# A change to a kernel

A Trainium2 kernel in raw Bass. Each change is traced through the code before it is run; then its result is given, and at the end why.

## The inputs

From the reference program:

~~~python
kernel_name = 'mk_hybrid_d1_jaxref_r8_2d2a67'
~~~

The reference program's inputs, by name, type and shape:

~~~text
L0_attn_a_q: float32 [16, 512, 128]
L0_attn_a_Wq: float32 [128, 128]
L0_attn_a_Wk: float32 [128, 128]
L0_attn_a_Wv: float32 [128, 128]
L0_attn_a_Wo: float32 [128, 128]
L0_attn_a_gamma: float32 [16]
L0_attn_b_norm_weight: float32 [128]
L0_attn_b_Lambda_re: float32 [32]
L0_attn_b_Lambda_im: float32 [32]
L0_attn_b_log_step: float32 [32]
L0_attn_b_B_re: float32 [32, 128]
L0_attn_b_B_im: float32 [32, 128]
L0_attn_b_C_re: float32 [128, 32]
L0_attn_b_C_im: float32 [128, 32]
L0_attn_b_D: float32 [128]
L0_ffn_ln_w: float32 [128]
L0_ffn_ln_b: float32 [128]
L0_ffn_Wqkv: float32 [1536, 128]
L0_ffn_Wout_l: float32 [128, 512]
L0_ffn_rt_q: float32 [1, 128]
L0_ffn_rt_kv: float32 [1, 128]
L0_ffn_gamma: float32 [128]
L0_ffn_Wq: float32 [512, 128]
L0_ffn_Wkv: float32 [1024, 128]
L0_ffn_Wout_h: float32 [128, 512]
L0_ffn_null_kv: float32 [2, 8, 64]
L0_ffn_null_q: float32 [128]
~~~

## The kernel

This version passes the check below. Parts that the changes do not touch are left out, as marked.

~~~python
from contextlib import ExitStack
import numpy as np
import concourse.bass as bass
from concourse import mybir
F32 = mybir.dt.float32
BF16 = mybir.dt.bfloat16
ALU = mybir.AluOpType
ACT = mybir.ActivationFunctionType
AX = mybir.AxisListType.X
P = 128
B, S, E = 16, 512, 128
NT = S // P
T = B * NT
BANK = 512
RH, RD = 16, 8
HEADS = [(u % 4) * 4 + u // 4 for u in range(RH)]
RCOLS = sum(P * (t + 1) for t in range(NT))
RDIAG = [P * t for t in range(NT)]
RREST = [0, 2 * BANK - P, 2 * BANK, BANK]
H, DH, W = 8, 64, 64
HP = H // 2
NQ, NKV = 64, 128
ITERS = 50
FETCH = 9.0 / 8.0
UNITS = 2 * NT
HU = H // 2
NP = 32
HALF_PI = float(np.float32(np.pi / 2))
TURN = 2 * np.pi
T1 = 6.28125
T2 = float(np.float32(int((TURN - T1) * 2 ** 21) / 2 ** 21))
T3 = float(np.float32(TURN - T1 - T2))
ROUND = float(1.5 * 2 ** 23)
def host_constants():
    f = np.float32
    c = {}
    c["ident"] = np.eye(P, dtype=f)
    ns = np.zeros((P, 2, 2 * RH), f)
    for p in range(P):
        for o in range(2):
            ns[p, o, RH * o + p % RH] = 1
    c["norm_sel"] = ns.reshape(P, -1)
    c["later_key"] = (np.arange(P)[:, None] > np.arange(P)[None, :]).astype(f)
    c["iota"] = np.concatenate([np.tile(np.arange(NQ + 1, dtype=f), (P, 1)),
                                np.tile(np.arange(NKV, dtype=f), (P, 1))], 1)
    c["count"] = np.arange(P, dtype=f).reshape(P, 1)
    rows = np.zeros((P, 4), f)
    k = np.array([NQ] * B + [NKV] * B, np.float64)
    rows[:2 * B, 0] = -np.log(np.minimum(k * FETCH, S).astype(f))
    rows[:2 * B, 1] = k
    rows[:2 * B, 2] = k + 1
    rows[B:2 * B, 3] = 1
    c["router_rows"] = rows
    sg = np.zeros((P, 2), f)
    for g in range(4):
        sg[g * NP:(g + 1) * NP, 0] = (-1, 1, 1, -1)[g]
        sg[g * NP:(g + 1) * NP, 1] = (1, -1, 1, -1)[g]
    c["ssm_sign"] = sg
    return c
def wait(e, sem, v):
    if isinstance(v, int) and v <= 0:
        return
    e.wait_ge(sem, v)
def apart(e):
    e.nop(nofuse=True)
def in_pairs(e, step):
    for i in range(B // 2):
        step(i)
def in_fours(e, step):
    for q in range(B // 2):
        step(q, q % 2)
class Semaphores:
    def __init__(self, nc, K, kind):
        self.nc, self.K, self.kind = nc, K, kind
        self.old, self.sems = K["stale"], []
    def __call__(self, name):
        name = self.kind + name
        if name not in self.K["sems"]:
            self.K["sems"][name] = self.K["ctx"].enter_context(self.nc.semaphore(name))
        self.sems.append(self.K["sems"][name])
        return self.sems[-1]
    def clear(self, e):
        for s in self.old:
# ... lines 84 to 89 stand in the diff
    def __call__(self, ins):
        self.n += 1
        ins.then_inc(self.sem, 1)
        self.e.wait_ge(self.sem, self.n)
def stage_rbf(nc, K, A):
    with ExitStack() as ctx:
        sb = lambda n, s, d=F32: ctx.enter_context(nc.sbuf_tensor("r_" + n, s, d))
        ps = lambda n, s, d=F32: ctx.enter_context(nc.psum_tensor("r_" + n, s, d))
        sem = Semaphores(nc, K, "r_")
        HH = RH // 2
        HALF = S // 2
        ON = NT * P
        RING = 5
        z = sb("z", [P, NT, P])
        zt = sb("zt", [P, S])
        sq = sb("sq", [P, 2, S])
        part = sb("part", [P, 2, 3, S], BF16)
        rest = sb("rest", [P, 2, S])
        npart = sb("npart", [P, 3, HALF], BF16)
        nrest = sb("nrest", [P, HALF])
        ones = sb("ones", [3, HH, S], BF16)
        ops = [sb(n, [P, 2, HH, S], BF16) for n in ("qs", "ks")]
        vp = sb("vp", [P, 2, NT, 4, 160])
        pr = sb("pr", [P, RING, 2, RCOLS])
        ot = sb("ot", [P, S])
        st = sb("st", [P, T, 6])
        rstd = sb("rstd", [P, T])
        cap = sb("cap", [P, RH, P], BF16)
        gq = sb("gq", [P, 1])
        gn = sb("gn", [P, 1])
        nbias = sb("nbias", [P, T])
        near = ps("near", [P, 2, BANK])
        far = ps("far", [P, 2, 2 * BANK])
        acc = ps("acc", [P, BANK])
        misc = ps("misc", [P, BANK])
        XQ = (0, NT, 2 * NT, T // 4, T // 2, 3 * T // 4, T)
        s_x = [sem(f"x{q}") for q in range(len(XQ) - 1)]
        s_w = sem("w")
        s_late = sem("late")
        s_ini = sem("ini")
        s_sd = sem("sd")
        s_one = sem("one")
        s_zero = sem("zero")
        s_z = sem("z")
        s_mp = sem("mp")
        s_me = sem("me")
        s_p1 = sem("p1")
        s_sq = sem("sq")
        s_p2 = sem("p2")
        s_p3 = sem("p3")
        s_on = sem("on")
        s_wm = sem("wm")
        s_wn = sem("wn")
        s_early = [sem(f"early{c}") for c in range(HH // 2)]
        s_ld = [[sem(f"ld{par}{c}") for c in range(2)] for par in range(2)]
        s_dg = sem("dg")
        s_of = sem("of")
        s_exd = sem("exd")
        s_exo = sem("exo")
        s_cap = sem("cap")
        s_mv = sem("mv")
        s_pv = sem("pv")
        s_ot = sem("ot")
        s_wo = sem("wo")
        s_xa = sem("xa")
        s_bn = sem("bn")
        s_nb = sem("nb")
        USES = 5
        PAIRS = RH // 2
        AHEAD = {0: (1, 3), 3: (1, 4), 5: (2, 0), 6: (2, 1), 7: (2, 2)}
        OUT_AT = 4
        NORM_AT = 4
        SLOTS = (((0, 3, 0), (3, 2, 1), (5, 1, 2)),
                 ((0, 1, 0), (1, 1, 1), (2, 1, 2), (3, 1, 0), (4, 1, 1), (5, 1, 0)))
        NORMS = 6 * RD
        ROWS = NORMS + 6
        MAIN = 16 * sum(len(v) for v in SLOTS)
        SIDE = 16 * 4
        READS = 16 * 4
        PIECES = (((3, 0),), ((3, 1), (2, 0)), ((2, 1), (1, 0)), ((1, 1), (0, 1)))
# ... lines 170 to 187 left out
        def _(sp):
# ... lines 189 to 253 left out
        def _(pe):
            def use(b, k):
                wait(pe, s_me, USES * b + k)
                if k == 0:
                    pe.wait_ge(s_z, b + 1)
                    for j in range(NT):
                        mm = nc.tensor.transpose(misc[:, j * P:(j + 1) * P], z[:, j, :], K["ident"][:])
# ... lines 261 to 349 left out
        def _(act):
# ... lines 351 to 429 left out
        def _(dve):
# ... lines 431 to 535 left out
        def _(pool):
# ... lines 537 to 544 left out
def stage_light(nc, K, tag, C=None):
    with ExitStack() as ctx:
        sb = lambda n, s, d=F32: ctx.enter_context(nc.sbuf_tensor(tag + "l_" + n, s, d))
        ps = lambda n, s, d=F32: ctx.enter_context(nc.psum_tensor(tag + "l_" + n, s, d))
# ... lines 549 to 566 left out
        sm = ps("sm", [P, 2, 2, BANK])
        tp = ps("tp", [P, BANK])
        xa = ps("xa", [P, 2, BANK])
        pj = ps("pj", [P, BANK])
# ... lines 571 to 577 left out
        s_sm = sem("sm")
# ... lines 579 to 593 left out
        if C:
# ... lines 595 to 600 left out
            s_yy = sem("yy")
# ... lines 602 to 631 left out
        def bank(b, k):
# ... lines 633 to 636 left out
        def _(sp):
# ... lines 638 to 653 left out
        def _(pe):
            def use(b, k):
                at = bank(b, k)
# ... lines 657 to 663 left out
                if k == 0:
                    pe.wait_ge(s_z, b + 1)
                    for j in range(NT):
                        mm = nc.tensor.transpose(at[:, j * P:(j + 1) * P], z[:, j, :], K["ident"][:])
                elif k <= 2 * HP:
                    c = (k - 1) // 2 + (k - 1) % 2 * HP
                    mm = nc.tensor.matmul(at, K["wqkv"][:, c * P:(c + 1) * P], xt[:], start=True, stop=True)
                else:
                    j = k - 1 - 2 * HP
                    mm = nc.tensor.matmul(at, xt[:, j * P:(j + 1) * P], K["wqkv"][:, 2 * H * DH:3 * H * DH],
                                          start=True, stop=True)
                mm.then_inc(s_pp, 1)
            def scores(n):
                b, par, u = place(n)
                i, g = u // 2, u % 2
                if u < 2:
                    pe.wait_ge(s_pe, USES * b + 5 + 4 * u)
                wait(pe, s_ex, n - 1)
                for half, there in ((0, i > 0), (1, i < NT - 1)):
                    if not there:
                        for e in range(2):
                            r = slice(64 * e, 64 * e + 64)
                            nc.tensor.matmul(sm[64 * half:64 * half + 64, u % 2, e, 0:2 * PW]
                                             .rearrange("p (h k) -> p h k", h=2)[:, :, P:],
                                             ones[r, :], none[r, :].rearrange("p (h k) -> p h k", h=2),
                                             start=True, stop=True)
                for cc in range(2):
                    c = 2 * g + cc
                    for side in range(2):
                        for e in range(2):
                            r = slice(64 * e, 64 * e + 64)
                            for w in range(2):
                                at = i * P + W * w
                                if side and not (i > 0 if w == 0 else i < NT - 1):
                                    continue
                                k0, kn = (at + W * (2 * w - 1), W) if side else (i * P, P)
                                mm = nc.tensor.matmul(
                                    sm[64 * w:64 * w + 64, u % 2, e, cc * PW + P * side:cc * PW + P * side + kn],
                                    qt[r, par, c, at:at + W], kt[r, par, c, k0:k0 + kn], start=True, stop=True)
                mm.then_inc(s_sm, 1)
            def turn(n):
                b, par, u = place(n)
                if u == 0 and b + 1 < B:
                    pe.wait_ge(s_pe, USES * (b + 1) + 1)
                pe.wait_ge(s_nm, n + 1)
                wait(pe, s_pt, n)
                for k in range(HU):
                    nc.tensor.transpose(tp[:, k * P:(k + 1) * P], pn[:, u % 2, k * P:(k + 1) * P], K["ident"][:])
                wait(pe, s_oe, n - n % 2)
                wait(pe, s_ps, n)
                for k in range(HU // 2):
                    mm = nc.tensor.transpose(xa[:, 0, XS + k * P:XS + (k + 1) * P],
                                             pn[:, u % 2, (HU + k) * P:(HU + k + 1) * P], K["ident"][:])
                mm.then_inc(s_t, 1)
            def values(n):
                b, par, u = place(n)
                i, g = u // 2, u % 2
                if u % 2 == 0 and u < 4:
                    pe.wait_ge(s_vs[u // 2], 32 * (b + 1))
                if C and n == 0:
                    pe.wait_ge(s_re, 1)
                if u % 2 == 0:
                    wait(pe, s_la, NT * b + i)
                wait(pe, s_oe, n)
                pe.wait_ge(s_pt, n + 1)
                pe.wait_ge(s_ps, n - n % 2 + 2)
                for cc in range(2):
                    for r in range(2):
                        rows = slice(64 * r, 64 * r + 64)
                        for e in range(2):
                            k = 2 * e + cc
                            nc.tensor.matmul(xa[64 * e:64 * e + 64, r, cc * P:(cc + 1) * P], vv[rows, par, i, cc, g, e, :],
                                             pt[rows, u % 2, k * P:(k + 1) * P], start=cc == 0, stop=False,
                                             skip_group_check=True)
                for half, j in ((0, i - 1), (1, i + 1)):
                    if not 0 <= j < NT:
                        continue
                    for cc in range(2):
                        rows = slice(64 * cc, 64 * cc + 64)
                        for e in range(2):
                            v = vs[rows, par, j, g, e, :] if cc == half else vv[rows, par, j, cc, g, e, :]
                            at = HU * P + e * P + half * W
                            mm = nc.tensor.matmul(xa[64 * e:64 * e + 64, cc, cc * P + half * W:cc * P + half * W + W], v,
                                                  pt[rows, u % 2, at:at + W], start=False, stop=True,
                                                  skip_group_check=True)
                mm.then_inc(s_pv, 1)
            def output(t, chunks):
                if t < 0:
                    return
                if chunks[0] == 0:
                    pe.wait_ge(s_oe, 2 * t + 2)
                for c in chunks:
                    mm = nc.tensor.matmul(xa[:, 1, XO:XO + P], ot[:, t % 2, c, :], K["wout_l"][:, c * P:(c + 1) * P],
# ... lines 757 to 762 stand in the diff
            scores(0)
            scores(1)
            def turn_rows(b):
                pe.wait_ge(s_y, b + 1)
                wait(pe, s_ye, b - 1)
                for j in range(NT):
                    mm = nc.tensor.transpose(tp[:, j * P:(j + 1) * P] if b % 2 == 0
                                             else xa[:, 0, j * P:(j + 1) * P], K["y"][:, b * NT + j, :], K["ident"][:])
                mm.then_inc(s_yy, 1)
            def score_rows(b):
                pe.wait_ge(s_ye, b + 1)
                nc.tensor.matmul(xa[:, 1, :], K["rtz"][:, 2 * B * b:2 * B * b + P], yt[:, b % 2, :],
                                 start=b == 0, stop=b == B - 1).then_inc(s_ss, 1)
            if C:
                turn_rows(0)
                turn_rows(1)
                pe.wait_ge(s_rt, 2)
                for b in range(B):
                    score_rows(b)
                    if b + 2 < B:
                        turn_rows(b + 2)
                    if b in WITH:
                        use(0, WITH[b])
                    if b == PAUSE:
                        scores(2)
                        scores(3)
                use(1, 0)
            else:
                for k in range(1 + 2 * HP, USES):
                    use(0, k)
                use(1, 0)
                scores(2)
                scores(3)
            def step(t):
                b, i = t // NT, t % NT
                more = b + 1 < B
                ahead = i == NT - 1 and b + 2 < B
                if more:
                    use(b + 1, 3 * i + 1)
                turn(2 * t)
                output(t - 1, (0,) if ahead else (0, 1))
                if more:
                    use(b + 1, 3 * i + 2)
                if not ahead:
                    output(t - 1, (2, 3))
                turn(2 * t + 1)
                if ahead:
                    output(t - 1, (1,))
                if more:
                    use(b + 1, 3 * i + 3)
                if ahead:
                    output(t - 1, (2, 3))
                    use(b + 2, 0)
                values(2 * t)
                if t + 2 < T:
                    scores(2 * t + 4)
                    scores(2 * t + 5)
                values(2 * t + 1)
            def places():
                pe.wait_ge(s_tk, LASTK + 1)
                pe.wait_ge(s_pe, USES * B)
                for j in range(NT):
                    mm = nc.tensor.transpose(pj[:, j * R2:(j + 1) * R2], some[:, j * P:(j + 1) * P],
                                             K["ident"][0:R2, 0:R2])
                mm.then_inc(s_tt, 1)
            for t in range(T):
                step(t)
            places()
            output(T - 1, (0, 1, 2, 3))
        @block.scalar
        def _(act):
            def leave(b, k):
                par = b % 2
                act.wait_ge(s_pp, USES * b + k + 1)
                at = bank(b, k)
                if k == 0:
                    ins = nc.scalar.activation(xt[:], at, ACT.Identity, scale=K["ln_w"][:, 0:1],
                                               bias=K["ln_b"][:, 0:1])
                elif k <= 2 * HP:
                    if k % 2:
                        ins = nc.scalar.activation(qt[:, par, k // 2, :], at, ACT.Copy, scale=SCALE)
                    else:
                        ins = nc.scalar.activation(kt[:, par, k // 2 - 1, :], at, ACT.Copy)
                else:
                    ins = nc.scalar.activation(vv[:, par, k - 1 - 2 * HP].rearrange("p c g e d -> p c g (e d)"),
                                               at.rearrange("p (g c d) -> p c g d", g=2, c=2), ACT.Copy)
                ins.then_inc(s_pe, 1)
            def leave_late(n):
                u = n % UNITS
                act.wait_ge(s_pv, n + 1)
                wait(act, s_oe, n - 1)
                nc.scalar.activation(late[:, u % 2, :], xa[:, 1, 0:2 * P], ACT.Copy).then_inc(s_ov, 1)
            def exps(n, heads):
                u = n % UNITS
                if heads[0] == 0:
                    act.wait_ge(s_nb, n + 1)
                    wait(act, s_nm, n - 1)
                for k in heads:
                    ins = nc.scalar.activation(p[:, u % 2, k, :], sm[:, u % 2, k // 2, k % 2 * PW:(k % 2 + 1) * PW],
# ... lines 862 to 957 left out
        def _(dve):
            def maxima(n):
# ... lines 960 to 962 left out
                nc.vector.tensor_reduce(nb[:, u % 2, :], sm[:, u % 2, :, 0:2 * PW].rearrange("p a (k c) -> p a k c", k=2),
# ... lines 964 to 1027 left out
            def constant(k):
# ... lines 1029 to 1086 left out
                elif k == 27:
                    v.tensor_scalar(c("dd"), K["ident"][:], K["ssm_d"][:, 0:1], None, ALU.mult)
# ... lines 1089 to 1216 left out
        def _(pool):
# ... lines 1218 to 1256 left out
def stage_heavy(nc, K, tag, stats, out=None):
    with ExitStack() as ctx:
# ... lines 1259 to 1280 left out
        W_ = ctx.enter_context(nc.psum_tensor(tag + "h_ps", [P, 2, 4, BANK], F32))
# ... lines 1282 to 1314 left out
        def _(sp):
# ... lines 1316 to 1330 left out
        def _(pe):
# ... lines 1332 to 1362 left out
            def turn(b, e):
# ... lines 1364 to 1366 left out
                nc.tensor.transpose(W_[0:HP, e, 3, 0:P], pr[:, e, :, NKV], K["ident"][:])
                for c in range(HP):
                    mm = nc.tensor.transpose(W_[:, e, 2, c * P:(c + 1) * P], pr[:, e, c, 0:NKV], K["ident"][:])
# ... lines 1370 to 1414 left out
        def _(act):
# ... lines 1416 to 1461 left out
        def _(pool):
# ... lines 1463 to 1474 left out
        def _(dve):
# ... lines 1476 to 1503 left out
            def nulls(b, e):
                dve.wait_ge(p_n, b + 1)
                nc.vector.tensor_tensor(pz[:, e],
                                        W_[0:HP, e, 3, 0:P].rearrange("p (o q) -> p o q", o=2).unsqueeze(2)
                                        .broadcast_to([HP, 2, HP, NQ]),
                                        K["ident"][0:HP, 0:HP].unsqueeze(1).unsqueeze(3).broadcast_to([HP, 2, HP, NQ]),
# ... lines 1510 to 1552 left out
def stage_ssm(nc, K, C):
    with ExitStack() as ctx:
        sb = lambda n, s, d=F32: ctx.enter_context(nc.sbuf_tensor("s_" + n, s, d))
        ps = lambda n, s, d=F32: ctx.enter_context(nc.psum_tensor("s_" + n, s, d))
# ... lines 1557 to 1580 left out
        tp = ps("tp", [P, 2, BANK])
        xx = ps("xx", [P, 2, BANK])
        yy = ps("yy", [P, 2, BANK])
        ty = ps("ty", [P, BANK])
        srow = ps("srow", [P, BANK])
# ... lines 1586 to 1618 left out
        def _(sp):
            sem.clear(sp)
        @block.vector
        def _(dve):
# ... lines 1623 to 1651 left out
            def residual(q):
# ... lines 1653 to 1655 left out
                v.tensor_tensor(xb, xb, yy[:].rearrange("p e (j d) -> p (e j) d", j=NT), ALU.add).then_inc(s_o, 1)
# ... lines 1657 to 1701 left out
            v.tensor_scalar(K["shift"][:], K["srow"][:], K["na"][:, 0:1], K["m"][:, 0:1],
                            ALU.min, ALU.subtract).then_inc(s_k, 1)
            dve.wait_ge(s_l, 2)
            v.scalar_tensor_tensor(K["na"][:], K["lns"][:], K["m"][:, 0:1], R[0:2 * B, 0:1], ALU.add, ALU.add)
        @block.scalar
        def _(act):
            a = nc.scalar.activation
            act.wait_ge(s_d, 1)
            a(K["rstd"][:], K["rstd"][:], ACT.Sqrt).then_inc(s_a, 1)
            act.wait_ge(s_b, 1)
            a(bbt[:], xx[:, 0, 0:P], ACT.Copy).then_inc(s_bt, 1)
            act.wait_ge(s_d, 5)
            a(r3[:], r3[:], ACT.Sqrt).then_inc(s_a, 1)
            act.wait_ge(s_d, 8)
            def rows(q):
                wait(act, s_t, q - 1)
                for j in range(2 * NT):
                    t = 2 * NT * q + j
                    ins = a(un[:, q % 2, j, :], K["x"][:, t, :], ACT.Identity, scale=a1[:, t:t + 1], bias=a0[:, t:t + 1])
                ins.then_inc(s_un, 1)
            def leave(q):
                act.wait_ge(s_t, q + 1)
                wait(act, s_y, q - UT + 1)
                a(ut[:, q % UT], tp[:], ACT.Copy, scale=K["norm_w"][:, 0:1]).then_inc(s_te, 1)
            def root(q):
                act.wait_ge(s_e, q + 1)
                a(K["rstd"][:, tiles(q)], K["rstd"][:, tiles(q)], ACT.Sqrt).then_inc(s_q, 1)
            def leave_result(q, e):
                act.wait_ge(s_yt, 2 * q + e + 1)
                wait(act, s_sc, 2 * q + e - 1)
                a(yt[:, e], ty[:], ACT.Copy).then_inc(s_ye, 1)
            def result(q):
                act.wait_ge(s_n, 2 * q + 2)
                for j in range(2 * NT):
                    t = 2 * NT * q + j
                    ins = a(K["y"][:, t, :], K["x"][:, t, :], ACT.Identity, scale=K["rstd"][:, t:t + 1],
                            bias=y0[:, t:t + 1])
                ins.then_inc(s_ny, 1)
            for p in range(-AFTER, N + AFTER):
                if 0 <= p + 3 < N:
                    rows(p + 3)
                if 0 <= p - 2 < N:
                    leave_result(p - 2, 0)
                if 0 <= p + 2 < N:
                    leave(p + 2)
                if 0 <= p - 1 < N:
                    root(p - 1)
                if 0 <= p - 2 < N:
                    leave_result(p - 2, 1)
                if 0 <= p - 1 < N:
                    result(p - 1)
            act.wait_ge(s_d, 12)
            a(two[:], two[:], ACT.Sqrt).then_inc(s_a, 1)
            nc.scalar.preload_act_table_set("natural_log_exp_and_others")
            act.wait_ge(s_sc, B)
            a(K["srow"][:], srow[0:2 * B, :], ACT.Copy).then_inc(s_re, 1)
            act.wait_ge(s_k, 1)
            a(K["shift"][:], K["shift"][:], ACT.Exp, accum_out=K["sum"][:]).then_inc(s_l, 1)
            act.wait_ge(s_l, 1)
            a(K["lns"][:], K["sum"][:], ACT.Ln).then_inc(s_l, 1)
        @block.gpsimd
        def _(pool):
            nc.gpsimd.memset(rtz[:], 0.0).then_inc(s_z, 1)
            pool.wait_ge(s_z, 1)
            nc.gpsimd.tensor_copy(rtz[:].rearrange("p (b c) -> p b c", b=B)[:, :, 0:2 * B:B],
                                  K["rt"][:].unsqueeze(1).broadcast_to([P, B, 2])).then_inc(s_z, 1)
            def kept(q):
                pool.wait_ge(s_un, q + 1)
                for j in range(2 * NT):
                    t = 2 * NT * q + j
                    ins = nc.gpsimd.tensor_scalar(K["x"][:, t, :], K["x"][:, t, :], h1[:, t:t + 1], h0[:, t:t + 1],
                                                  ALU.mult, ALU.add)
                ins.then_inc(s_h, 1)
            kept(0)
            for q in range(N):
                pool.wait_ge(s_r, q + 1)
                wait(pool, s_s, q)
                nc.gpsimd.tensor_tensor(wi[:], t1[:], t2[:], ALU.add).then_inc(s_w, 1)
                if q + 1 < N:
                    kept(q + 1)
# ... lines 1782 to 1787 stand in the diff
                for e in range(2):
                    for j in range(NT):
                        mm = nc.tensor.transpose(tp[:, e, j * P:(j + 1) * P], un[:, q % 2, NT * e + j, :], K["ident"][:])
                mm.then_inc(s_t, 1)
            def inputs(q):
                if q == 0:
                    pe.wait_ge(s_bt, 1)
                pe.wait_ge(s_te, q + 1)
                wait(pe, s_r, q)
                for k in range(2):
                    for e in range(2):
                        mm = nc.tensor.matmul(xx[64 * e:64 * e + 64, k, :], bbt[:, 64 * k:64 * k + 64],
                                              ut[:, q % UT, e, :], start=True, stop=True)
                mm.then_inc(s_x, 1)
            def outputs(q):
                pe.wait_ge(s_v, q + 1)
                wait(pe, s_o, q)
                for w, g in ((v1, C["g1"]), (v2, C["g2"])):
                    for j in range(NT):
                        for e in range(2):
                            r, at = slice(64 * e, 64 * e + 64), slice(j * P, (j + 1) * P)
                            nc.tensor.matmul(yy[:, e, at], w[r, q % 2, at], g[r, :], start=w is v1 and j == 0, stop=False,
                                             skip_group_check=True)
                for j in range(NT):
                    for e in range(2):
                        at = slice(j * P, (j + 1) * P)
                        mm = nc.tensor.matmul(yy[:, e, at], ut[:, q % UT, e, at], C["dd"][:], start=False,
                                              stop=j == NT - 1, skip_group_check=True)
                mm.then_inc(s_y, 1)
            def turn_result(q, e):
                if e == 0:
                    pe.wait_ge(s_ny, q + 1)
                wait(pe, s_ye, 2 * q + e)
                for j in range(NT):
                    mm = nc.tensor.transpose(ty[:, j * P:(j + 1) * P], K["y"][:, NT * (2 * q + e) + j, :], K["ident"][:])
                mm.then_inc(s_yt, 1)
            def score(b):
                pe.wait_ge(s_ye, b + 1)
                nc.tensor.matmul(srow[0:2 * B, :], rtz[:, 2 * B * b:2 * B * (b + 1)], yt[:, b % 2, :],
                                 start=b == 0, stop=b == B - 1).then_inc(s_sc, 1)
            for p in range(-AFTER, N + AFTER):
                if 0 <= p + 1 < N:
                    inputs(p + 1)
                if 0 <= p - 2 < N:
                    turn_result(p - 2, 0)
                if 0 <= p + 2 < N:
                    turn(p + 2)
                if 0 <= p - 2 < N:
                    turn_result(p - 2, 1)
                if 0 <= p < N:
                    outputs(p)
                if 0 <= p - 2 < N:
                    if p == 2:
                        pe.wait_ge(s_z, 2)
                    score(2 * (p - 2))
                    score(2 * (p - 2) + 1)
        work.close()
        sem.end()
def program(nc, A, out):
    with ExitStack() as ctx:
        sb = lambda n, s, d=F32: ctx.enter_context(nc.sbuf_tensor("k_" + n, s, d))
        K = {"x": sb("x", [P, T, E]), "mv": sb("mv", [P, T, 2]), "ctx": ctx, "sems": {}, "stale": []}
        loads = []
        def load(name, src, shape):
            K[name] = sb(name, shape)
            loads.append((K[name][:], src))
        for n in ("ident", "norm_sel", "later_key"):
            load(n, A["c_" + n], [P, A["c_" + n].shape[1]])
        for n in ("wq", "wk", "wv", "wo"):
            load(n, A[n], [P, E])
        load("gam", A["gam"].partition_broadcast(P), [P, RH])
        load("gam_p", A["gam_p"], [P, 1])
        K["first"], K["later"] = loads[:], loads
        del loads[:]
        for n in ("iota", "count", "router_rows", "ssm_sign"):
            load(n, A["c_" + n], [P, A["c_" + n].shape[1]])
        load("wqkv", A["wqkv"], [P, 3 * H * DH])
        for n in ("wout_l", "wq_h", "wk_h", "wv_h", "wout_h"):
            load(n, A[n], [P, H * DH])
        load("rt", A["rt"], [P, 2])
# ... lines 1868 to 1888 left out
        C = {n: sb("c_" + n, [P, 1]) for n in ("dt", "mag", "th", "n", "sin", "cos", "t", "lr", "li", "den",
                                               "fr", "fi", "ck", "sk", "ck2", "sk2")}
# ... lines 1891 to 1901 left out
        with nc.Block() as block:
            @block.gpsimd
            def _(pool):
                for s in K["stale"]:
                    pool.sem_clear(s)
def lay_out(inp):
# ... lines 1908 to 1921 left out
    r["wqkv"] = f("Wqkv").T
# ... lines 1923 to 1955 left out
~~~

## The check

Each version is built for the chip and then run in the instruction-level simulator with its race detector on. The run must end, and the outputs must be finite and agree with the reference within bounds. A version can fail by a data race, a semaphore race, a deadlock, NaN or inf, wrong values, a read of memory that it has not written, or a refusal by the build. The simulator fills memory that was never written with NaN and refuses most reads of bytes that still belong to an earlier tile.

## Change 1, to the kernel above

~~~diff
--- before.py
+++ after.py
@@ -84,6 +84,9 @@
             e.sem_clear(s)
     def end(self):
         self.K["stale"] = self.sems
+def idle_products(nc, K, bank, n):
+    for _ in range(n):
+        nc.tensor.matmul(bank, K["ident"][:], K["wqkv"][:, 0:BANK], start=True, stop=True)
 class Chain:
     def __init__(self, e, sem):
         self.e, self.sem, self.n = e, sem, 0
@@ -757,6 +760,7 @@
                                           start=(c == 0), stop=(c == HP - 1))
                 if chunks[-1] == HP - 1:
                     mm.then_inc(s_w, 1)
+            idle_products(nc, K, sm[:, 0, 0, :], 4 if C else 1)
             for k in range(1 + 2 * HP):
                 use(0, k)
             pe.wait_ge(s_i, 1)
@@ -1782,6 +1786,7 @@
         @block.tensor
         def _(pe):
             nc.tensor.transpose(xx[:, 0, 0:P], C["bb"][:], K["ident"][:]).then_inc(s_b, 1)
+            idle_products(nc, K, yy[:, 0, :], 4)
             def turn(q):
                 pe.wait_ge(s_un, q + 1)
                 wait(pe, s_te, q)
~~~

### Trace

1. The diff, hunk by hunk.
 - Hunk 1 adds `idle_products`: n matmuls into `bank`, stationary `K["ident"][:]`, moving `K["wqkv"][:, 0:BANK]`, start and stop both True, no semaphore.
 - Hunk 2 calls it in `stage_light` on PE ahead of `use(0, 0)`, target `sm[:, 0, 0, :]`, 4 times with C, else once.
 - Hunk 3 calls it in `stage_ssm` on PE after the transpose into `xx[:, 0, 0:P]`, target `yy[:, 0, :]`, 4 times.

2. Operand legality. `sm` is [128, 2, 2, 512] fp32, so `sm[:, 0, 0, :]` is [128, 512], 2048 bytes per partition. `yy[:, 0, :]` of [128, 2, 512] has the same size. The Trainium skill's PSUM page limits one matmul output to one 2 KiB bank, and both targets fill exactly one. The stationary is 128x128. `load("wqkv", A["wqkv"], [P, 3 * H * DH])` gives 1536 columns, so 0:512 is inside. Both operands default to F32 in SBUF, start at partition 0 and share K = 128. No allocation grows. `BANK` and `K` are in scope in both places.

3. Is `wqkv` in SBUF before the first added read? It is allocated in `program`'s context and appended to `loads`, the list kept as `K["later"]`. `stage_rbf` owns `s_late`, whose name matches that list, but its DMA and wait lines are left out. In `stage_light`, `leave(0, 0)` on ACT reads `K["ln_w"]` after only `act.wait_ge(s_pp, ...)`, and PE raises `s_pp` itself. The unchanged matmul in `use(0, 1)` reads `K["wqkv"]`, though lines 657-663 ahead of it are not shown. The printed structure points to constants finished in the earlier block; this remains the least visible point.

4. The same question for `stage_ssm`. It reads `C["dd"]`, and `stage_light` writes that in `constant(27)`, so the C-form light stage comes before ssm. That stage has already used all of `wqkv` in its projections. `K["wqkv"]` has no printed writer other than its load. The new ssm reads therefore see finished, finite data.

5. Light, first trip on PE. Four products write `sm[:, 0, 0, :]`. Then `use(0, 0)` through `use(0, 8)` run (HP = 4), then `pe.wait_ge(s_i, 1)`, then `scores(0)`, where u % 2 = 0 writes `sm[..., 0, e, ...]`. Could an old product land over a score? The PSUM page says matmuls start and complete in program order, so PSUM writes land in issue order. If the unseen `bank(b, k)` chose this bank, the writes would still be ordered, and ACT reads only after a later matmul raises `s_pp`.

6. Readers of that bank. `maxima` and `exps` read `sm[:, u % 2, ...]`. The increment `mm.then_inc(s_sm, 1)` sits on the last score matmul, behind every idle product. ACT's exps wait on `s_nb`, which follows the maxima; the wait at the head of `maxima` is in omitted lines, but it guards the same score writes as before. `s_sm` totals do not change, because the added matmuls carry no increment. Middle and last trips (n = 64, 127) contain no added instruction.

7. Accumulation bits in light. The idle products set has_written over all 512 columns of bank 0. Every matmul in `scores` has start=True, so none adds onto the product. `values` and `output` accumulate in `xa`, a different tensor, and `start` in another bank leaves its bits alone.

8. Ssm. The transpose writes `xx` and raises `s_b`; ACT then copies `xx[:, 0, 0:P]` while the products write `yy[:, 0, :]`. `tp`, `xx` and `yy` take two banks each, so there is no common bank and no collision. The first real write is `outputs(0)`: for w = v1, j = 0, e = 0 it has `start=w is v1 and j == 0`, i.e. True. That clears the bits of the whole bank across all four quadrants, since the output covers 128 partitions. Columns 128-511 at j = 1..3 then find clear bits and overwrite. At q = 0 no stale product survives; q = 1 and the last q are as before.

9. Who reads `yy` early? `residual(q)` adds `yy[:]`; its wait is left out, but the only PE signal for that data is `mm.then_inc(s_y, 1)`, at the end of `outputs` and behind the products. Nothing printed touches `yy` sooner.

10. Reused PSUM from the preceding stage. Can the immediate write at stage start meet an old reader? Each stage has its own block, and the old ssm code already issued an unguarded PE write to `xx` first. That alone proves little for `yy`, but `sem.clear(sp)` clears the previous stage's semaphores at once, which requires that stage's increments of them and waits on them to be complete; with no wait printed before it, the block boundary likely gives that order, and with it the order for PE's first writes. The block boundary serves `yy` and `sm` alike.

11. Deadlock: no wait was added, and the products depend on nothing. They merely delay `use(0, 0)` and `turn(0)`.

12. Weighing: no fault was found. The riskiest access is the early `K["wqkv"]` read in light, supported by the `later` loads belonging to the rbf stage. The stale bits in `yy` are closed by `start=w is v1 and j == 0`. The forecast is a pass, with its residual doubt in the unseen load wait.

Verdict before the run: it passes the check (chance of passing: 93 in 100).

### Result

The version passed the check. It also gave the right result on a Trainium2 chip.

## Why change 1 passed

A near version failed with a data race:

~~~text
PsumBankConflict: PSUM bank conflict (core 0): PE WRITE(f1l_sm) and the earlier DVE READ(f1l_sm) both use PSUM bank 0, partitions 0-31, and nothing orders them: the earlier instruction is DVE instruction #948 and engine PE is only synchronized with DVE instructions through #915.
Prior Instruction I-16518 : DVE TensorReduce wait:S[l_sm]>=1 out=[dt.float32@f1l_nb_set:[[8, 128], [1, 4]]] in=[dt.float32@f1l_sm_set:[[2048, 128], [512, 2], [192, 2], [1, 192]]] op=AluOpType.max axis=AxisListType.X negate=True  update:S[l_nb]++1
[cut]
~~~

From that version to this one:

~~~diff
--- before.py
+++ after.py
@@ -761,4 +761,5 @@
                 if chunks[-1] == HP - 1:
                     mm.then_inc(s_w, 1)
+            idle_products(nc, K, sm[:, 0, 0, :], 4 if C else 1)
             for k in range(1 + 2 * HP):
                 use(0, k)
@@ -777,5 +778,4 @@
                 nc.tensor.matmul(xa[:, 1, :], K["rtz"][:, 2 * B * b:2 * B * b + P], yt[:, b % 2, :],
                                  start=b == 0, stop=b == B - 1).then_inc(s_ss, 1)
-            idle_products(nc, K, sm[:, 0, 0, :], 6 if C else 1)
             if C:
                 turn_rows(0)
~~~

The easiest place to break this is `sm[:, 0, 0, :]`, the bank that `scores(0)` fills and that DVE's `maxima` and ACT's `exps` read. The new line `idle_products(nc, K, sm[:, 0, 0, :], 4 if C else 1)` stands before `use(0, 0)` and before `scores(0)`, so no reader in this stage has yet been released: `s_sm` rises only through `mm.then_inc(s_sm, 1)` at the end of `scores`. The skill's PSUM page has PE writes land in issue order, so the scores replace the products.

The near version issued six products (with C) after `scores(0)` and `scores(1)`. By then `s_sm` could release the first `maxima`. The message shows that reader, a DVE TensorReduce with `wait:S[l_sm]>=1` over `f1l_sm`, against a PE write in bank 0 that nothing orders. No PE wait printed between `scores(0)` and that call covers the read. The rule comes from the message and the PSUM page: two engines on one bank and quadrant need an order.

In ssm, `start=w is v1 and j == 0` clears the bits that the products left in `yy`, so the first result overwrites them.

The trace in hindsight. The forecast was right. Steps 5 and 6 decided it: the products precede every score, and the readers are released only by the later `s_sm` increment. Step 3 rested on unseen load waits, step 6 on the unseen wait of `maxima`, step 9 on the unseen wait of `residual`, and step 10 on an inference about the block boundary. The message prints the DVE wait as `S[l_sm]>=1`, which confirms step 6. The pass settles in the simulator the doubts about `wqkv`, `yy` and the stage boundary, and the chip run gave the right result.

To carry over. When dummy matmuls are added to a PSUM bank, check that they sit before the first increment that releases a reader of that bank, or behind a wait on its readers, and that the next real accumulation group there begins with a start that clears the bank.
